# A change to a kernel

A Trainium2 kernel in raw Bass. Each change is traced through the code before it is run; then its result is given, and at the end why.

## The inputs

From the reference program:

~~~python
kernel_name = 'mk_metaformer_d1_conv_nchw768_r4_ed4381'
~~~

The reference program's inputs, by name, type and shape:

~~~text
x: float32 [8, 192, 16, 16]
L0_conv_Wq: float32 [192, 192]
L0_conv_Wk: float32 [192, 192]
L0_conv_Wv: float32 [192, 192]
L0_conv_Wo_w: float32 [192, 192]
L0_conv_Wo_b: float32 [192]
L0_conv_rel_pos_bias: float32 [12, 225]
L0_conv_rel_coords: int32 [64, 64]
L0_ffn_gate_w: float32 [192, 6]
L0_ffn_gate_b: float32 [6]
L0_ffn_w1: float32 [6, 192, 768]
L0_ffn_b1: float32 [6, 768]
L0_ffn_w2: float32 [6, 768, 192]
L0_ffn_b2: float32 [6, 192]
~~~

## The kernel

This version passes the check below. Parts that the changes do not touch are left out, as marked.

~~~python
import concourse.bass as bass
from concourse import mybir
from contextlib import ExitStack
import numpy as np
B, C, IMG = 8, 192, 16
WIN = 8
L = WIN * WIN
NH, HD = 12, 16
P = 128
N = B * IMG * IMG
NT = N // P
CH = C // 2
PAIRS = CH // (2 * HD)
# ... lines 14 to 16 left out
CAP = N + P
PADROW = E * CAP
NBLK = (2 * N + E * (P - 1)) // P
ROW = C + 2
SKIP = 1 << 20
EP = 8
PART = 3
REST = C - P
# ... lines 25 to 28 left out
DOWN0 = 4
NPART = 2 * E + NCH
HW_F = F // 2
RC = 512
# ... lines 33 to 39 stand in the diff
for _name, _w in (("ident", P), ("before", P), ("parity", 2), ("experts", 2 * E), ("region", E),
                  ("relrow", 2)):
    _at[_name] = (_n, _n + _w)
    _n += _w
NCONST = _n
def constants():
# ... lines 46 to 50 left out
    put("ident", np.eye(P))
    put("before", p[:, None] < p[None, :])
    put("parity", (p[:, None] // HD) % 2 == np.arange(2)[None, :])
    put("experts", np.tile(np.arange(E), 2)[None, :])
    put("region", (np.arange(E) * CAP)[None, :])
    put("relrow", np.stack([p, np.where(p >= 2 * P - NREL, p + NREL - P, -1)], 1))
    table = np.concatenate([np.repeat(np.arange(NBLK), E), (np.arange(E)[None, :] <= np.arange(E)[:, None]).reshape(-1),
                            np.arange(NBLK) * P]).astype(np.float32)[None, :]
    place = 2 * (p[:, None, None] + P * np.arange(NT)[None, :, None]) + np.arange(2)[None, None, :]
    places = np.concatenate([place.reshape(P, 2 * NT), np.full((P, 1), SKIP)], 1).astype(np.int32)
    return c, table, places
def program(nc, x, wqT, wkT, wvT, woT, wo_b, relT, coords, gate_w, gate_b, w1, b1, w2, b2,
# ... lines 63 to 68 left out
    made = nc.dram_tensor("made", [2 * N, C], f32, kind="Internal").ap()
    with ExitStack() as ctx:
        def sb(name, shape, dt=f32):
            return ctx.enter_context(nc.sbuf_tensor(name, shape, dt))
        def sem(name):
            return ctx.enter_context(nc.semaphore(name))
        cst = sb("cst", [P, NCONST])
        places = sb("places", [P, 2 * NT + 1], i32)
        wq, wk, wv = (sb(n, [CH, 2, C]) for n in ("wq", "wk", "wv"))
        wo = sb("wo", [CH + 1, 2, C])
        gw = sb("gw", [CH + 1, 2, EP])
        w1h, w1m, w1l = (sb(n, [P, E, F], f32r) for n in ("w1h", "w1m", "w1l"))
        w1e = sb("w1e", [REST + 2, E, F], f32r)
        w2s = sb("w2s", [P, E * FT, 2 * C], f32r)
# ... lines 83 to 94 stand in the diff
        c_all = arena[0:1, 3 * RC:3 * RC + (NBLK + E) * E + NBLK]
        split = sb("split", [P, 4 * RC], f32r)
        hTh = split[:, 0:F].rearrange("p (f t) -> p f t", f=FT)
        hTl = split[:, F:2 * F].rearrange("p (f t) -> p f t", f=FT)
        ytok = sb("ytok", [P, NT, C])
# ... lines 100 to 103 left out
        xn = xpad[:, 0:C]
        xnT = sb("xnT", [CH, 2, P])
        qT = sb("qT", [CH, 2, P])
        kbd = sb("kbd", [CH, 2, 2, 2, L])
        vbd = [sb(f"vbd{n}", [P, 2, NH // 2, 2, HD + 1]) for n in range(2)]
        soft = sb("soft", [P, 3 * NH * L])
        prob = [soft[:, n * NH * L:(n + 1) * NH * L].rearrange("p (h m) -> p h m", h=NH) for n in range(2)]
        pT = soft[:, 2 * NH * L:3 * NH * L].rearrange("p (a b) -> p a b", a=NH // 2)
        hot = [ytok[:, 4:NT, :].rearrange("p a c -> p (a c)").bitcast(bf16)[:, 0:L * L].rearrange("p (m l) -> p m l", m=L),
               soft[:, :].bitcast(bf16)[:, 0:L * L].rearrange("p (m l) -> p m l", m=L)]
        hid = pT[:, :, :].rearrange("p a b -> p (a b)")
        oT = sb("oT", [CH + 1, 2, P])
        rmax = sb("rmax", [P, NH])
        inv = sb("inv", [P, NH])
        osb = sb("osb", [P, C])
        relraw, *relrest = (osb[:, n * 2 * NH:(n + 1) * 2 * NH].rearrange("p (k h) -> p k h", k=2) for n in range(3))
        rel3 = osb[:, 6 * NH:9 * NH].bitcast(bf16).rearrange("p (k h t) -> p k h t", k=2, t=3)
        crdi = qT[0:L, 0, 0:L].bitcast(i32)
        crdf = qT[0:L, 0, L:2 * L]
        crdc = qT[0:L, 1, 0:L // 2].bitcast(bf16)
# ... lines 124 to 126 left out
        row = [[sb(f"row{n}{k}", [P, ROW]) for k in range(2)] for n in range(2)]
# ... lines 128 to 137 left out
        gates = sb("gates", [P, 2, NT])
        gtmp = sb("gtmp", [P, NT])
        tot_i, nb_i, pad_i = (sb(n, [1, E], i32) for n in ("tot_i", "nb_i", "pad_i"))
        tot_f, nb_f, last_f = (sb(n, [1, E]) for n in ("tot_f", "nb_f", "last_f"))
        tri = arena[0:1, 0:E * E].rearrange("p (a b) -> p a b", a=E)
        past, past_n = (arena[0:1, n * RC:n * RC + NBLK * E].rearrange("p (a b) -> p a b", a=NBLK) for n in (1, 2))
        exp_f, base_f, off_f = (sb(n, [1, NBLK]) for n in ("exp_f", "base_f", "off_f"))
        exp_i, off_i = (sb(n, [1, NBLK], i32) for n in ("exp_i", "off_i"))
        xh, xl, xm, xe = (split[:, 2 * F + n * P:2 * F + (n + 1) * P] for n in range(4))
# ... lines 147 to 153 stand in the diff
        bank = [ctx.enter_context(nc.psum_tensor(f"bank{n}", [P, 512], f32)) for n in range(4)]
        up_ps = ctx.enter_context(nc.psum_tensor("up_ps", [P, 4, 512], f32))
        s_ps = up_ps[:, 0:3, 0:2 * P]
        bank7 = up_ps[:, 3, :]
# ... lines 158 to 167 stand in the diff
            return up_ps[:, 2, :] if t.last() else bank[1]
        ident = cst[:, slice(*_at["ident"])]
        before = cst[:, slice(*_at["before"])]
        parity = cst[:, slice(*_at["parity"])]
        experts = cst[:, slice(*_at["experts"])].rearrange("p (k e) -> p k e", k=2)
        region = cst[:, slice(*_at["region"])]
        relrow = cst[:, slice(*_at["relrow"])]
        s_const, s_bload = sem("s_const"), sem("s_bload")
        s_crd = sem("s_crd")
        s_xin = sem("s_xin")
        s_raw1 = [sem("s_raw10"), sem("s_raw11")]
# ... lines 179 to 185 stand in the diff
        a_qk, a_exp, a_pT, a_xn, a_xl, a_row, a_o, a_v = (
            sem(n) for n in ("a_qk", "a_exp", "a_pT", "a_xn", "a_xl", "a_row", "a_o", "a_v"))
        v_max, v_sub, v_x, v_mv, v_xn, v_inv, v_o = (
            sem(n) for n in ("v_max", "v_sub", "v_x", "v_mv", "v_xn", "v_inv", "v_o"))
        v_top, v_topi, v_pick, v_cnt, v_gap = (sem(n) for n in ("v_top", "v_topi", "v_pick", "v_cnt", "v_gap"))
        v_y, v_st2, v_mv2, v_xl, v_sp, v_slot, v_seen = (
            sem(n) for n in ("v_y", "v_st2", "v_mv2", "v_xl", "v_sp", "v_slot", "v_seen"))
        g_ve, g_rs, g_ve2, g_rs2, g_dst = (sem(n) for n in ("g_ve", "g_rs", "g_ve2", "g_rs2", "g_dst"))
        s_scat = [sem("s_scat0"), sem("s_scat1")]
        p_tot, v_tab, v_gate, a_gate, s_pad = (sem(n) for n in ("p_tot", "v_tab", "v_gate", "a_gate", "s_pad"))
        s_rowin = [sem("s_rowin0"), sem("s_rowin1")]
        p_bx, p_up, p_hT, p_dn = (sem(n) for n in ("p_bx", "p_up", "p_hT", "p_dn"))
        a_hi, a_gelu, a_ylow = (sem(n) for n in ("a_hi", "a_gelu", "a_ylow"))
        v_lo, v_bxh, v_bx, v_ring, v_yrow = (sem(n) for n in ("v_lo", "v_bxh", "v_bx", "v_ring", "v_yrow"))
        s_b2, g_b2 = sem("s_b2"), sem("g_b2")
        s_made = [sem("s_made0"), sem("s_made1")]
        s_back = [sem(f"s_back{n}") for n in range(B)]
        s_table = sem("s_table")
# ... lines 204 to 210 stand in the diff
                self.pair = i + d // 2
            def there(self, ahead=0):
                return not self.fixed or 0 <= self.n + ahead < NT
            def last(self):
                return self.fixed and self.n == NT - 1
            def after(self, k):
                return not self.fixed or self.n >= k
# ... lines 218 to 229 left out
        def pad_rows(eng, first):
            eng.wait_ge(g_dst, 3)
            eng.wait_ge(v_tab, 2)
            for e in range(first, E, 2):
                at = eng.value_load(pad_i[0:1, e:e + 1], min_val=e * CAP, max_val=e * CAP + N)
                eng.dma_start(routed[bass.ds(at, P), :], xpad[:, :]).then_inc(s_pad, 16)
        @block.sync
        def _(sp):
# ... lines 238 to 244 left out
            def load_first(e):
                sp.dma_start(raw1[0][:, :], w1[bass.ds(e, 1), 0:P, :].rearrange("a p f -> (a p) f")).then_inc(s_raw1[0], 16)
            def load_rest(e):
                for n in range(2):
                    sp.dma_start(raw1[e % 2][n * REST:(n + 1) * REST, :], w1[e, P:C, :]).then_inc(s_raw1[e % 2], 16)
# ... lines 250 to 259 left out
            sp.dma_start(crdi[:, :], coords.rearrange("(a b) -> a b", a=L)).then_inc(s_crd, 16)
# ... lines 261 to 283 left out
            def slot_(i, r):
                load_x(Tile(i, r + 3))
                if r == 0 and (not isinstance(i, int) or DOWN0 + i < NCH):
                    if isinstance(i, int) and i == 0:
                        sp.wait_ge(s_lo, EARLY.index(("down", 2)) + 1)
                    elif isinstance(i, int) and i >= E + 1:
                        sp.wait_ge(s_lo, NEARLY + 2 * E + i - E)
                    else:
                        sp.wait_ge(s_lo, NEARLY + 2 * i)
                    load_down(DOWN0 + i, 0)
                if r == 1 and (not isinstance(i, int) or i + 1 < E):
                    sp.wait_ge(s_lo, NEARLY + 2 * i + 1)
                    load_first(i + 1)
# ... lines 297 to 304 left out
            sp.wait_ge(s_bias, NGRP)
# ... lines 306 to 308 left out
            for n in range(2):
                sp.wait_ge(s_scat[n], 32 * (NT // 2))
            sp.wait_ge(s_pad, 16 * (E + 1))
            sp.wait_ge(v_tab, 12)
            def load_rows(b, par):
                if not isinstance(b, int) or b >= 2:
                    sp.wait_ge(v_ring, b - 1)
                at = sp.value_load(off_i[0:1, bass.ds(b, 1)], min_val=0, max_val=PADROW)
                sp.dma_start(rowin[par][:, :], routed[bass.ds(at, P), :]).then_inc(s_rowin[par], 16)
# ... lines 318 to 333 left out
        def _(pool):
            def rstd_of(t, ready, mv_, veps_, rstd_, g_v, g_r, eps):
# ... lines 336 to 338 left out
                pool.tensor_scalar(veps_[:, :], mv_[:, 1:2], eps, None, ALU.add).then_inc(g_v, 1)
# ... lines 340 to 348 left out
            def down_lo(c, par):
                pool.tensor_tensor(w2s[:, bass.ds(c * (FT // 2), FT // 2), C:2 * C], raw2[par][:, :, :],
                                   w2s[:, bass.ds(c * (FT // 2), FT // 2), 0:C].bitcast(f32), ALU.subtract).then_inc(s_lo, 1)
# ... lines 352 to 358 left out
            def slot_(i, r):
                rstd_of(Tile(i, r - 2), v_mv2, mv2, veps2, rstd2, g_ve2, g_rs2, 1e-5)
                t = Tile(i, r - 3)
                if t.there():
                    pool.wait_ge(a_row, t.n + 1)
                    wait_apart(pool, v_slot, t.n + 1)
                    for k in range(2):
                        pool.indirect_dma_start(
                            out=routed[:, :], out_offset=bass.IndirectOffsetOnAxis(ap=slot[t.par][:, k:k + 1], axis=0),
                            in_=row[t.par][k][:, :], in_offset=None).then_inc(s_scat[t.par], 16)
                rstd_of(Tile(i, r + 2), v_mv, mv, veps, rstd, g_ve, g_rs, 1e-6)
                if r == 1 and (not isinstance(i, int) or 0 <= i < E):
                    pool.wait_ge(s_hi, NEARLY + 2 * i + 1)
                    first_lo(i)
                if r == 0 and (not isinstance(i, int) or 1 <= i and DOWN0 + i <= NCH):
                    pool.wait_ge(s_hi, NEARLY + (2 * i if not isinstance(i, int) or i <= E else E + i))
                    down_lo(DOWN0 - 1 + i, 0)
# ... lines 376 to 385 left out
            with pool.Fori(LOOP_A, E) as i:
                slot_(i, 0)
                slot_(i, 1)
            for s in range(2 * E, NT):
                slot_(s // 2, s % 2)
            pool.wait_ge(p_xn, NT)
            pool.memset(xpad[:, :], 0.0).then_inc(g_dst, 1)
            pool.wait_ge(g_dst, 1)
            pool.tensor_copy(xpad[:, C:C + 1].bitcast(i32), places[:, 2 * NT:2 * NT + 1]).then_inc(g_dst, 2)
            for s in range(NT, LAST + 1):
                slot_(s // 2, s % 2)
# ... lines 397 to 399 left out
            def add_b2(b, par):
                e = pool.value_load(exp_i[0:1, bass.ds(b, 1)], min_val=0, max_val=E - 1)
                pool.wait_ge(a_ylow, b + 1)
                pool.tensor_tensor(ylow[par][:, :], ylow[par][:, :], b2all[:, bass.ds(e * C, C)], ALU.add).then_inc(g_b2, 1)
            def store_rows(b, par):
                add_b2(b, par)
                wait_apart(pool, v_yrow, b + 1)
                pool.indirect_dma_start(
                    out=made[:, :], out_offset=bass.IndirectOffsetOnAxis(ap=dest[par][:, :], axis=0),
                    in_=yrow[par][:, 0:C], in_offset=None, bounds_check=bound, oob_is_err=False).then_inc(s_made[par], 16)
            with pool.Fori(0, NBLK // 2) as i:
                store_rows(2 * i, 0)
                store_rows(2 * i + 1, 1)
            if NBLK % 2:
                store_rows(NBLK - 1, 0)
        @block.scalar
        def _(act):
# ... lines 417 to 425 stand in the diff
                    act.wait_ge(p_v, t.n)
                for k in range(2):
                    ins = act.activation(windowed(xnT[:, k, :]), windows(bank[0][0:CH, k * P:(k + 1) * P]), ACT.Copy)
                ins.then_inc(a_xn, 1)
            def turned(t):
# ... lines 431 to 433 left out
                act.activation(pT[:, 0:3, :], banks_pT(t)[0].rearrange("p (a b) -> p a b", a=3), ACT.Copy).then_inc(a_pT, 1)
                act.activation(pT[:, 3:6, :], banks_pT(t)[1].rearrange("p (a b) -> p a b", a=3), ACT.Copy).then_inc(a_pT, 1)
# ... lines 436 to 438 left out
            def projected(t):
# ... lines 440 to 442 left out
                act.activation(qT[:, :, :], bank[2][0:CH, 0:2 * P].rearrange("p (k n) -> p k n", k=2),
                               ACT.Copy, scale=float(HD) ** -0.5)
                for h in range(2):
                    ins = act.activation(kbd[:, :, :, h, :],
                                         bank[2][0:CH, 2 * P:4 * P].rearrange("p (k w m) -> p k w m", k=2, w=2),
                                         ACT.Copy, scale=parity[0:CH, h:h + 1])
                ins.then_inc(a_qk, 1)
            def xl_flip(t):
# ... lines 451 to 453 left out
                act.activation(xlT[0:CH, :, :], bank7[0:CH, 0:2 * P].rearrange("p (k n) -> p k n", k=2),
                               ACT.Copy).then_inc(a_xl, 1)
            def o_flip(t):
# ... lines 457 to 459 left out
                for k in range(2):
                    ins = act.activation(windows(oT[0:CH, k, :]), windowed(bank_o(t)[0:CH, k * P:(k + 1) * P]), ACT.Copy)
                ins.then_inc(a_o, 1)
            def values(t):
                act.wait_ge(p_v, t.n + 1)
# ... lines 465 to 473 stand in the diff
                    act.wait_ge(s_scat[t.par], 32 * t.pair)
                act.wait_ge(v_xl, t.n + 1)
                act.activation(row[t.par][1][:, 0:C], row[t.par][0][:, 0:C], ACT.Copy).then_inc(a_row, 1)
            def slot_(i, r):
                new, soon, now, last, old = (Tile(i, r + d) for d in (2, 1, 0, -1, -2))
                if last.there():
                    turned(last)
                if now.there():
                    exponentials(now)
                if soon.there():
                    projected(soon)
                if old.there():
                    xl_flip(old)
                if last.there():
                    o_flip(last)
                if soon.there():
                    values(soon)
                if old.there():
                    second_row(old)
                if new.there():
                    xn_flip(new)
                if r == 0 and (not isinstance(i, int) or 0 <= i < E):
                    act.wait_ge(s_raw1[0], 16 * E + 16 * (i + 1))
                    act.activation(w1h[:, bass.ds(i, 1), :].rearrange("p a f -> p (a f)"), raw1[0][:, :],
                                   ACT.Copy).then_inc(s_hi, 1)
                if r == 1 and (not isinstance(i, int) or 0 <= i and DOWN0 + i < NCH):
                    act.wait_ge(s_raw2[0], 16 * DOWN0 // 2 + 16 * (i + 1))
                    down_hi(DOWN0 + i, 0)
            def down_hi(c, par):
                act.activation(w2s[:, bass.ds(c * (FT // 2), FT // 2), 0:C], raw2[par][:, :, :], ACT.Copy).then_inc(s_hi, 1)
            def early_hi(n):
                kind, m = EARLY[n]
                if kind == "rest":
                    act.wait_ge(s_raw1[m % 2], 32 * (m // 2 + 1))
                    act.activation(w1m[:, m, :], raw1[m % 2][:, :], ACT.Copy).then_inc(s_hi, 1)
# ... lines 509 to 521 stand in the diff
                early_hi(n)
            for s in range(0, 2 * LOOP_A):
                slot_(s // 2, s % 2)
            with act.Fori(LOOP_A, E) as i:
                slot_(i, 0)
                slot_(i, 1)
            for s in range(2 * E, LAST):
                slot_(s // 2, s % 2)
            pad_rows(act, 1)
            act.wait_ge(v_gap, NT)
            act.activation(gates[:, 1, :], gtmp[:, :], ACT.Exp).then_inc(a_gate, 1)
            def gelu(b):
# ... lines 534 to 536 left out
                act.activation(hid.rearrange("p (n c) -> p n c", n=2), up_ps[:, 0:2, 0:HW_F], ACT.Gelu).then_inc(a_gelu, 1)
            def hi(b):
# ... lines 539 to 541 left out
                for n in range(2):
                    act.activation(hTh[:, 3 * n:3 * n + 3, :], up_ps[:, 2 + n, 0:3 * P].rearrange("p (a b) -> p a b", a=3),
                                   ACT.Copy).then_inc(a_hi, 1)
            def ylow_(b, par):
# ... lines 546 to 548 left out
                act.activation(ylow[par][:, :], bank_y(par)[:, C:2 * C], ACT.Copy).then_inc(a_ylow, 1)
# ... lines 550 to 557 left out
            with act.Fori(1, (NBLK - 1) // 2) as i:
# ... lines 559 to 562 left out
            for b in range(B):
                act.wait_ge(p_z, 2 * b + 2)
                act.activation(oc[b], bank[2 + b % 2][0:CH, :].rearrange("p (k n) -> p k n", k=2),
                               ACT.Copy).then_inc(a_z, 1)
        @block.vector
        def _(dve):
# ... lines 569 to 572 left out
            for n in range(2):
                dve.memset(vbd[n][:, :, :, :, :], 0.0)
                for k in range(2):
                    dve.memset(row[n][k][:, C:ROW], 0.0)
            dve.memset(gw[0:CH, :, E:EP], 0.0)
            dve.memset(gw[CH:CH + 1, 1, E:EP], NEG).then_inc(s_set, 1)
# ... lines 579 to 585 stand in the diff
            dve.tensor_copy(crdc[:, :], bank[2][0:L, 0:L]).then_inc(s_cast, 1)
            dve.tensor_copy(earlier[:, :], before)
            dve.wait_ge(s_set, 1)
            for n in range(2):
                for h in range(2):
                    ins = dve.memset(vbd[n][h * L:(h + 1) * L, :, :, h, HD], 1.0)
            ins.then_inc(s_set, 1)
            def rel_part(k):
                of = relrest[k - 2] if k >= 2 else relraw
                dve.wait_ge(s_rel, 2 * k - 1)
                dve.tensor_tensor(relrest[k - 1][:, :, :], of[:, :, :], rel3[:, :, :, k - 1], ALU.subtract).then_inc(s_rel, 1)
                dve.wait_ge(s_rel, 2 * k)
                dve.tensor_copy(rel3[:, :, :, k], relrest[k - 1][:, :, :]).then_inc(s_rel, 1)
# ... lines 599 to 615 stand in the diff
                if t.after(1):
                    wait_apart(dve, v_mv, t.n)
                dve.bn_stats(st[:, :], bank[0][:, 0:C]).then_inc(v_x, 1)
                if t.after(1):
# ... lines 620 to 623 left out
            def x_normed(t):
# ... lines 625 to 627 left out
                dve.tensor_scalar(xn[:, :], bank[0][:, 0:C], mv[:, 0:1], rstd[:, 0:1],
                                  ALU.subtract, ALU.mult).then_inc(v_xn, 1)
            def soft(t):
# ... lines 631 to 633 left out
                shown = s_ps.rearrange("p j (q m) -> p j q m", q=4)
                most = rmax[:, :].rearrange("p (j q) -> p j q", j=PAIRS)
# ... lines 636 to 639 left out
                dve.tensor_tensor(prob[t.par].rearrange("p (j q) m -> p j q m", j=PAIRS), shown,
                                  most.unsqueeze(3).to_broadcast([P, PAIRS, 4, L]), ALU.subtract).then_inc(v_sub, 1)
            def rows_of(t):
# ... lines 643 to 645 left out
                dve.tensor_scalar(row[t.par][0][:, 0:C], ytok[:, bass.ds(t.n, 1), :].rearrange("p a c -> p (a c)"),
                                  mv2[:, 0:1], rstd2[:, 0:1], ALU.subtract, ALU.mult).then_inc(v_xl, 1)
            def weighed(t):
# ... lines 649 to 652 left out
                dve.reciprocal(inv[:, :], o3[:, :, HD]).then_inc(v_inv, 1)
# ... lines 654 to 656 left out
                dve.tensor_tensor(osb[:, :].rearrange("p (h d) -> p h d", h=NH), o3[:, :, 0:HD],
                                  inv[:, :].unsqueeze(2).to_broadcast([P, NH, HD]), ALU.mult).then_inc(v_o, 1)
# ... lines 659 to 661 left out
            def choose(t):
# ... lines 663 to 672 left out
                dve.tensor_tensor(pick[t.par][:, :, :], experts, topi[:, 0:2].unsqueeze(2).to_broadcast([P, 2, E]),
                                  ALU.is_equal).then_inc(v_pick, 1)
# ... lines 675 to 678 left out
                dve.tensor_tensor(cnt[t.par][:, :], pick[t.par][:, 0, :], pick[t.par][:, 1, :],
                                  ALU.add).then_inc(v_cnt, 1)
            def residual(t):
                dve.wait_ge(p_y, t.n + 1)
                yt = ytok[:, bass.ds(t.n, 1), :].rearrange("p a c -> p (a c)")
                dve.tensor_tensor(yt, bank_o(t)[:, 0:C], yt, ALU.add).then_inc(v_y, 1)
            def places_found(t):
# ... lines 686 to 688 left out
                dve.tensor_tensor(slot_p[:, :, :], pick[t.par][:, :, :],
                                  bank7[:, 0:E].unsqueeze(1).to_broadcast([P, 2, E]), ALU.mult).then_inc(v_sp, 1)
                dve.tensor_tensor(seen[:, :], seen[:, :], cnt[t.par][:, :], ALU.add).then_inc(v_seen, 1)
# ... lines 692 to 694 left out
                with nc.allow_low_precision(reason="a whole number and zeros"):
                    dve.tensor_reduce(slot[t.par][:, :], slot_p[:, :, :], AX.X, ALU.add).then_inc(v_slot, 1)
# ... lines 697 to 706 left out
            def slot_(i, r):
                new, now, last, old = Tile(i, r + 2), Tile(i, r), Tile(i, r - 1), Tile(i, r - 2)
                if now.there():
                    soft(now)
                if old.there():
                    rows_of(old)
                if new.there():
                    x_in(new)
                if last.there():
                    weighed(last)
                if new.there():
                    x_normed(new)
                if old.there():
                    places_of(old)
                    choose(old)
                if last.there():
                    residual(last)
                if old.there():
                    places_found(old)
                if last.there():
                    moments(last)
            for n in range(NSTEP):
                one_hots(n)
                if n == 1:
# ... lines 731 to 742 stand in the diff
            dve.tensor_tensor(b1parts[1], b1raw, b1parts[0].bitcast(f32), ALU.subtract).then_inc(s_parts, 1)
            for s in range(0, 2 * LOOP_A):
                slot_(s // 2, s % 2)
            with dve.Fori(LOOP_A, NCH // 2) as i:
                slot_(i, 0)
                slot_(i, 1)
            for s in range(NCH, LAST + 1):
                slot_(s // 2, s % 2)
# ... lines 751 to 757 left out
            dve.tensor_copy(pad_i[:, :], bank[0][0:1, 0:E])
            then(dve.scalar_tensor_tensor(out=tot_f[:, :], in0=bank[0][0:1, 0:E], scalar=float(P - 1), in1=region[0:1, :],
                                          op0=ALU.add, op1=ALU.subtract))
# ... lines 761 to 764 left out
            then(dve.tensor_tensor(tri[:, :, :], c_upto,
                                   nbb.to_broadcast([1, E, E]), ALU.mult))
            then(dve.tensor_reduce(last_f[:, :], tri[:, :, :], AX.X, ALU.add))
            then(dve.tensor_tensor(past[:, :, :], c_block,
                                   last_f[:, :].unsqueeze(1).to_broadcast([1, NBLK, E]), ALU.is_ge))
            then(dve.tensor_tensor(past_n[:, :, :], past[:, :, :], nbb.to_broadcast([1, NBLK, E]), ALU.mult))
            dve.tensor_reduce(exp_f[:, :], past[:, :, :], AX.X, ALU.add)
            then(dve.tensor_reduce(base_f[:, :], past_n[:, :, :], AX.X, ALU.add))
            then(dve.scalar_tensor_tensor(out=off_f[:, :], in0=base_f[:, :], scalar=-float(P), in1=c_row,
                                          op0=ALU.mult, op1=ALU.add))
# ... lines 775 to 784 left out
            def x_parts(b, par):
# ... lines 786 to 792 left out
                dve.tensor_copy(ring[:, bass.ds(b, 1)], rowin[par][:, C:C + 1].bitcast(i32)).then_inc(v_ring, 1)
# ... lines 794 to 801 left out
            def y_out(b, par, turn):
# ... lines 803 to 807 left out
                dve.tensor_tensor(yrow[par][:, 0:C], bank_y(par)[:, 0:C], ylow[par][:, :], ALU.add).then_inc(v_yrow, 1)
# ... lines 809 to 819 left out
            with dve.Fori(1, (NBLK - 3) // 2) as i:
# ... lines 821 to 825 left out
            def gated(t, k):
# ... lines 827 to 833 left out
                dve.scalar_tensor_tensor(out=z[t % 4], in0=back[:, t, k * C:(k + 1) * C], scalar=gates[:, k, t:t + 1],
                                         in1=z[t % 4] if k else ytok[:, t, :], op0=ALU.mult,
                                         op1=ALU.add).then_inc(v_z if k else v_z1, 1)
            dve.wait_ge(v_gate, 2)
            for t in range(0, NT, 2):
                for k in range(2):
                    gated(t, k)
                    gated(t + 1, k)
        @block.tensor
        def _(pe):
            def mm(o, a, b_, start=True, stop=True):
# ... lines 845 to 863 stand in the diff
                if t.after(1):
                    pe.wait_ge(a_xn, t.n)
                for k in range(2):
                    ins = pe.transpose(bank[0][:, k * CH:(k + 1) * CH], xin[:, k, :], ident[0:CH, 0:CH])
                ins.then_inc(p_x, 1)
            def xn_turn(t):
                pe.wait_ge(v_xn, t.n + 1)
                pe.wait_ge(v_x, t.n + 1)
# ... lines 872 to 889 stand in the diff
                    pe.wait_ge(v_sub, NT)
                if t.after(1) and not t.last():
                    pe.wait_ge(a_pT, 2 * t.n)
                if t.after(2) and not t.last():
# ... lines 894 to 896 left out
                for x_ in range(NH // 2):
                    o = banks_pT(t)[x_ // 3][:, (x_ % 3) * P:(x_ % 3 + 1) * P]
                    at = 4 * (x_ % PAIRS) + 2 * (x_ // PAIRS)
                    ins = pe.transpose(o, prob[t.par][:, at:at + 2, :], ident)
                ins.then_inc(p_pT, 1)
            def scores(t):
                pe.wait_ge(a_qk, t.n + 1)
                for half in range(2):
                    for w in range(2):
                        for j in range(PAIRS):
                            ins = pe.matmul(s_ps[w * L:(w + 1) * L, j, half * P:(half + 1) * P],
                                            qT[32 * j:32 * j + 32, half, w * L:(w + 1) * L],
                                            kbd[32 * j:32 * j + 32, half, w, :, :], start=False, stop=True,
                                            skip_group_check=True)
                ins.then_inc(p_s, 1)
            def project(t):
# ... lines 913 to 915 left out
                for n, w_sb in enumerate((wq, wk)):
                    for half in range(2):
                        for k in range(2):
                            ins = mm(bank[2][0:CH, (2 * n + half) * P:(2 * n + half + 1) * P],
                                     w_sb[:, k, half * CH:(half + 1) * CH], xnT[:, k, :], start=k == 0, stop=k == 1)
                ins.then_inc(p_qk, 1)
            def weigh(t):
# ... lines 923 to 926 left out
                for j in range(NH // 2):
                    for w in range(2):
                        ins = mm(bank_o(t)[w * L:(w + 1) * L, j * 2 * (HD + 1):(j + 1) * 2 * (HD + 1)],
                                 pT[:, j, w * L:(w + 1) * L], vbd[t.par][:, w, j, :, :])
                ins.then_inc(p_o, 1)
            def xl_turn(t):
# ... lines 933 to 937 left out
                for k in range(2):
                    ins = pe.transpose(bank7[0:CH, k * P:(k + 1) * P], row[t.par][0][:, k * CH:(k + 1) * CH], ident)
                ins.then_inc(p_xl, 1)
            def values(t):
                if t.after(2):
# ... lines 943 to 954 stand in the diff
                for k in range(2):
                    ins = pe.transpose(bank_o(t)[0:CH, k * P:(k + 1) * P], osb[:, k * CH:(k + 1) * CH], ident)
                ins.then_inc(p_oT, 1)
            def gate(t):
                pe.wait_ge(a_xl, t.n + 1)
                for k in range(2):
                    ins = mm(bank7[:, 0:EP], xlT[0:CH + k, k, :], gw[0:CH + k, k, :], start=k == 0, stop=k == 1)
                ins.then_inc(p_gate, 1)
            def y_of(t):
                pe.wait_ge(a_o, t.n + 1)
                for k in range(2):
                    ins = mm(bank_o(t)[:, 0:C], oT[0:CH + k, k, :], wo[0:CH + k, k, :], start=k == 0, stop=k == 1)
                ins.then_inc(p_y, 1)
            def count(t):
# ... lines 969 to 971 left out
                mm(bank7[:, 0:E], earlier[:, :], cnt[t.par][:, :], stop=False)
                mm(bank7[:, 0:E], ones[:, :], seen[:, :], start=False).then_inc(p_pos, 1)
            def slot_(i, r):
                new, soon, now, last, old = (Tile(i, r + d) for d in (2, 1, 0, -1, -2))
                if now.there():
                    scores(now)
                if last.there() and not last.last():
                    exponentials(last)
                if new.there():
                    x_turn(new)
                if soon.there():
                    project(soon)
                if last.there():
                    weigh(last)
                if old.there():
                    xl_turn(old)
                if soon.there():
# ... lines 989 to 1001 stand in the diff
                    exponentials(now)
                if old.there():
                    count(old)
            pe.wait_ge(s_const, 16 * 3)
            pe.wait_ge(s_cast, 1)
            pe.transpose(bank[2][0:L, 0:L], crdf[:, :], ident[0:L, 0:L]).then_inc(p_crd, 1)
            pe.wait_ge(s_cast, 2)
            spread(0)
            spread(1)
            x_turn(Tile(0, 0))
            spread(2)
            pe.wait_ge(s_rel, 5)
            pe.wait_ge(s_set, 2)
            for n in range(NSTEP):
                gather(n)
                if n + 3 < NSTEP:
# ... lines 1018 to 1032 stand in the diff
            def expert(b):
                return pe.value_load(exp_i[0:1, bass.ds(b, 1)], min_val=0, max_val=E - 1)
            def rows_in(b, par, done):
                pe.wait_ge(s_rowin[par], done)
                if not isinstance(b, int) or b >= 1:
                    pe.wait_ge(v_bx, b)
                pe.transpose(bank[0][:, 0:P], rowin[par][:, 0:P], ident)
                ins = pe.transpose(bank[0][0:REST, P:2 * P], rowin[par][:, P:C], ident)
                ins.then_inc(p_bx, 1)
            def up(b, e):
# ... lines 1043 to 1046 left out
                for n in range(2):
                    for k, (part, w_sb, rows) in enumerate(products):
                        w_e = w_sb[0:rows, :, :].rearrange("p a f -> p (a f)")[:, bass.ds(e * F + n * HW_F, HW_F)]
                        ins = mm(up_ps[:, n, 0:HW_F], part[0:rows, :], w_e, start=k == 0, stop=k == len(products) - 1)
                ins.then_inc(p_up, 1)
            def hidT(b):
# ... lines 1053 to 1055 left out
                for f in range(FT):
                    ins = pe.transpose(up_ps[:, 2 + f // 3, (f % 3) * P:(f % 3 + 1) * P], hid[:, f * P:(f + 1) * P], ident)
                ins.then_inc(p_hT, 1)
            def down(b, par, e):
                if not isinstance(b, int) or b >= 2:
                    pe.wait_ge(v_yrow, b - 1)
                at2 = e * (FT * 2 * C)
# ... lines 1063 to 1118 left out
~~~

## The check

Each version is built for the chip and then run in the instruction-level simulator with its race detector on. The run must end, and the outputs must be finite and agree with the reference within bounds. A version can fail by a data race, a semaphore race, a deadlock, NaN or inf, wrong values, a read of memory that it has not written, or a refusal by the build. The simulator fills memory that was never written with NaN and refuses most reads of bytes that still belong to an earlier tile.

## Change 1, to the kernel above

~~~diff
--- before.py
+++ after.py
@@ -33,7 +33,8 @@
 NSTEP = L * L // RC
 MS = RC // L
 GM = 14
-NGRP = -(-L // GM)
+MP = L // 2
+NGRP = -(-MP // GM)
 NLOAD = 9
 _at = {}
 _n = 0
@@ -83,12 +84,11 @@
         b2all = sb("b2all", [P, E * C])
         raw1 = [sb(f"raw1_{n}", [P, F]) for n in range(2)]
         raw2 = [sb(f"raw2_{n}", [P, FT // 2, C]) for n in range(2)]
-        bias = sb("bias", [P, PART, NH, L], bf16)
-        eye = sb("eye", [P, P], bf16)
+        bias = sb("bias", [P, PART, NH, MP], bf16)
+        twice = sb("twice", [P, P], bf16)
         ones = sb("ones", [P, P], bf16)
         earlier = sb("earlier", [P, P], bf16)
         arena = sb("arena", [P, 4 * RC])
-        crdb = arena[:, :].bitcast(bf16)[:, 0:L * L]
         c_block = arena[0:1, 3 * RC:3 * RC + NBLK * E].rearrange("p (a b) -> p a b", a=NBLK)
         c_upto = arena[0:1, 3 * RC + NBLK * E:3 * RC + NBLK * E + E * E].rearrange("p (a b) -> p a b", a=E)
         c_row = arena[0:1, 3 * RC + (NBLK + E) * E:3 * RC + (NBLK + E) * E + NBLK]
@@ -147,7 +147,7 @@
         ylow = [prob[n][:, 6:9, :].rearrange("p a b -> p (a b)") for n in range(2)]
         ring = sb("ring", [P, NBLK], i32)
         dest = [sb(f"dest{n}", [P, 1], i32) for n in range(2)]
-        free = [arena[:, n * 4 * P:(n + 1) * 4 * P] for n in range(4)] + [bias[:, :, :, :].bitcast(f32).rearrange("p t a b -> p (t a b)"), hid, raw1[0], raw1[1]]
+        free = [arena[:, n * 4 * P:(n + 1) * 4 * P] for n in range(4)] + [bias[:, :, :, :].bitcast(f32).rearrange("p t a b -> p (t a b)")[:, 0:4 * P], hid, raw1[0], raw1[1]]
         oc = [part[0:CH, 0:4 * P].rearrange("p (k n) -> p k n", k=2) for part in free]
         back = w2s[:, 0:NT, :].bitcast(f32)
         z = [prob[n % 2][:, n // 2 * 3:n // 2 * 3 + 3, :].rearrange("p a b -> p (a b)") for n in range(4)]
@@ -158,10 +158,8 @@
         def banks_pT(t):
             a, b = (up_ps[:, 0, :], up_ps[:, 1, :]) if t.last() else (bank7, bank[3])
             return a[:, 0:3 * P], b[:, 0:3 * P]
-        def gathered(m):
-            g = m // GM
-            at = up_ps[:, g, :] if g < 4 else bank[1][:, :]
-            return at[:, m % GM * 3 * NH:(m % GM + 1) * 3 * NH]
+        def gathered(q):
+            return up_ps[:, q // GM, q % GM * PART * NH:(q % GM + 1) * PART * NH]
         def bank_y(par):
             return bank[1 + 2 * par]
         def bank_o(t):
@@ -179,7 +177,7 @@
         s_raw2 = [sem("s_raw20"), sem("s_raw21")]
         s_set, s_rel, s_apart = sem("s_set"), sem("s_rel"), sem("s_apart")
         s_parts, s_rows = sem("s_parts"), sem("s_rows")
-        s_cast, p_crd, p_bc, a_bc, s_hot, p_gat, s_bias = (sem(n) for n in ("s_cast", "p_crd", "p_bc", "a_bc", "s_hot", "p_gat", "s_bias"))
+        s_cast, p_crd, p_bc, s_hot, p_gat, s_bias = (sem(n) for n in ("s_cast", "p_crd", "p_bc", "s_hot", "p_gat", "s_bias"))
         s_hi, s_lo = sem("s_hi"), sem("s_lo")
         (p_x, p_xn, p_qk, p_v, p_s, p_pT, p_o, p_oT, p_y, p_xl, p_gate, p_pos) = (
             sem(n) for n in ("p_x", "p_xn", "p_qk", "p_v", "p_s", "p_pT", "p_o", "p_oT", "p_y", "p_xl", "p_gate", "p_pos"))
@@ -204,7 +202,7 @@
         v_z1, v_z, p_z, a_z = (sem(n) for n in ("v_z1", "v_z", "p_z", "a_z"))
         s_out = sem("s_out")
         FIRST, LAST = -2, NT + 2
-        LOOP_A, LOOP_B = 2, NT // 2 - 1
+        LOOP_A = 2
         class Tile:
             def __init__(self, i, d):
                 self.n, self.par, self.fixed = 2 * i + d, d % 2, isinstance(i, int)
@@ -417,9 +415,6 @@
             act.dma_start(cst[:, :], const_d).then_inc(s_const, 16)
             for k, a in enumerate((0, NREL - P)):
                 act.dma_start(relraw[:, k, :], relT[a:a + P, :]).then_inc(s_const, 16)
-            def spread(n):
-                act.wait_ge(p_bc, n + 1)
-                act.activation(crdb[:, n * RC:(n + 1) * RC], bank[2 + n % 2][:, :], ACT.Copy).then_inc(a_bc, 1)
             def xn_flip(t):
                 act.wait_ge(p_xn, t.n + 1)
                 if t.after(1):
@@ -465,9 +460,10 @@
                 if t.after(2):
                     act.wait_ge(p_o, t.n - 1)
                 for h in range(2):
-                    half = slice(h * L, (h + 1) * L)
-                    ins = act.activation(vbd[t.par][half, :, :, h, 0:HD],
-                                         bank[3][half, 0:C].rearrange("p (w j d) -> p w j d", w=2, d=HD), ACT.Copy)
+                    for w in range(2):
+                        ins = act.activation(
+                            vbd[t.par][h * L:(h + 1) * L, w, :, h, 0:HD],
+                            bank[3][w * L:(w + 1) * L, 0:C].rearrange("p (j h d) -> p j h d", h=2, d=HD)[:, :, h, :], ACT.Copy)
                 ins.then_inc(a_v, 1)
             def second_row(t):
                 if t.after(2):
@@ -509,13 +505,10 @@
                 else:
                     act.wait_ge(s_raw2[m % 2], 16 * (m // 2 + 1))
                     down_hi(m, m % 2)
-            for n in range(NSTEP):
-                spread(n)
-                if n == 5:
-                    xn_flip(Tile(0, 0))
-                if n >= 3:
-                    early_hi(n - 3)
-            for n in range(5, 8):
+            for n in range(3):
+                early_hi(n)
+            xn_flip(Tile(0, 0))
+            for n in range(3, 8):
                 early_hi(n)
             slot_(-1, 1)
             for n in range(8, NEARLY):
@@ -579,7 +572,8 @@
             dve.wait_ge(s_crd, 16)
             dve.tensor_copy(crdf[:, :], crdi[:, :]).then_inc(s_cast, 1)
             dve.wait_ge(s_const, 16 * 3)
-            dve.tensor_copy(eye[:, :], ident)
+            for w in range(2):
+                dve.tensor_tensor(twice[:, w * L:(w + 1) * L], ident[:, 0:L], ident[:, L:P], ALU.add)
             dve.tensor_scalar(seen[:, :], experts[:, 0, :], float(CAP // P), None, ALU.mult)
             dve.tensor_copy(rel3[:, :, :, 0], relraw[:, :, :]).then_inc(s_rel, 1)
             dve.wait_ge(p_crd, 1)
@@ -599,17 +593,16 @@
             rel_part(1)
             rel_part(2)
             def one_hots(n):
-                dve.wait_ge(a_bc, n + 1)
+                dve.wait_ge(p_bc, n + 1)
                 for k in range(2):
                     ins = dve.tensor_scalar(hot[k][:, n * MS:(n + 1) * MS, :].rearrange("p m l -> p (m l)"),
-                                            crdb[:, n * RC:(n + 1) * RC], relrow[:, k:k + 1], None, ALU.is_equal)
+                                            bank[2 + n % 2][:, :], relrow[:, k:k + 1], None, ALU.is_equal)
                 ins.then_inc(s_hot, 1)
             def bias_of(g):
-                a, b = g * GM, min(L, (g + 1) * GM)
-                at = up_ps[:, g, :] if g < 4 else bank[1][:, :]
+                a, b = g * GM, min(MP, (g + 1) * GM)
                 dve.wait_ge(p_gat, g + 1)
-                dve.tensor_copy(bias[:, :, :, a:b].rearrange("p t h m -> p m h t"),
-                                at[:, 0:(b - a) * PART * NH].rearrange("p (m h t) -> p m h t", h=NH, t=PART)).then_inc(s_bias, 1)
+                dve.tensor_copy(bias[:, :, :, a:b],
+                                up_ps[:, g, 0:(b - a) * PART * NH].rearrange("p (m h t) -> p t h m", h=NH, t=PART)).then_inc(s_bias, 1)
             def x_in(t):
                 dve.wait_ge(p_x, t.n + 1)
                 dve.tensor_copy(ytok[:, bass.ds(t.n, 1), :].rearrange("p a c -> p (a c)"), bank[0][:, 0:C])
@@ -731,12 +724,10 @@
                     x_in(Tile(0, 0))
                 if n == 4:
                     x_normed(Tile(0, 0))
+            for g in range(NGRP):
+                bias_of(g)
             x_in(Tile(0, 1))
-            for g in range(2):
-                bias_of(g)
             x_normed(Tile(0, 1))
-            for g in range(2, NGRP):
-                bias_of(g)
             dve.wait_ge(s_bload, 16 * NLOAD)
             dve.tensor_copy(b1parts[0], b1raw).then_inc(s_parts, 1)
             dve.wait_ge(s_parts, 1)
@@ -845,19 +836,18 @@
                 return pe.matmul(o, a, b_, start=start, stop=stop)
             def spread(n):
                 if n >= 2:
-                    pe.wait_ge(a_bc, n - 1)
+                    pe.wait_ge(s_hot, n - 1)
                 for q in range(MS):
                     ins = mm(bank[2 + n % 2][:, q * L:(q + 1) * L],
-                             eye[0:L, n * MS + q:n * MS + q + 1].to_broadcast([L, P]), crdc[:, :])
+                             twice[0:L, n * MS + q:n * MS + q + 1].to_broadcast([L, P]), crdc[:, :])
                 ins.then_inc(p_bc, 1)
             def gather(n):
                 pe.wait_ge(s_hot, n + 1)
-                for m in range(n * MS, (n + 1) * MS):
+                for q in range(n * MS // 2, (n + 1) * MS // 2):
                     for k in range(2):
-                        for w in range(2):
-                            ins = mm(gathered(m)[w * L:(w + 1) * L, :], hot[k][:, m, :],
-                                     rel3[:, k, :, :].rearrange("p h t -> p (h t)"), start=k == 0, stop=k == 1)
-                    if m % GM == GM - 1 or m == L - 1:
+                        ins = mm(gathered(q), hot[k][:, 2 * q:2 * q + 2, :].rearrange("p m l -> p (m l)"),
+                                 rel3[:, k, :, :].rearrange("p h t -> p (h t)"), start=k == 0, stop=k == 1)
+                    if q % GM == GM - 1 or q == MP - 1:
                         ins.then_inc(p_gat, 1)
             def x_turn(t):
                 pe.wait_ge(s_xin, 16 * (t.n + 1))
@@ -872,18 +862,20 @@
                 for k in range(2):
                     ins = pe.transpose(bank[0][0:CH, k * P:(k + 1) * P], xn[:, k * CH:(k + 1) * CH], ident)
                 ins.then_inc(p_xn, 1)
-            def position(t, part):
+            def position(t):
                 if not t.there():
                     return
                 if t.fixed and t.n == 0:
                     pe.wait_ge(s_bias, NGRP)
                 if t.after(1):
                     pe.wait_ge(v_sub, t.n)
-                for j in part:
-                    for of in range(PART):
-                        mm(s_ps[:, j, :], eye[:, :],
-                           bias[:, of, :, :].rearrange("p (k j h) m -> p k j (h m)", k=2, j=PAIRS)[:, :, j, :],
-                           start=of == 0, stop=of == PART - 1)
+                for of in range(PART):
+                    for n, j in enumerate((0, 1, 2, 0, 1, 2)):
+                        odd = n % 2
+                        half = slice(odd * L, (odd + 1) * L)
+                        mm(s_ps[:, j, :].rearrange("p (q m two) -> p two q m", two=2, m=MP)[:, odd, :, :], twice[half, :],
+                           bias[half, of, :, :].rearrange("p (k j h) m -> p j k h m", k=2, j=PAIRS)[:, j, :, :, :],
+                           start=of == 0 and n < PAIRS, stop=of == PART - 1 and n >= PAIRS)
             def exponentials(t):
                 pe.wait_ge(a_exp, t.n + 1)
                 if t.last():
@@ -943,12 +935,8 @@
                     pe.wait_ge(a_pT, 2 * t.n - 2)
                 elif t.n == 1:
                     pe.wait_ge(a_v, 1)
-                for w in range(2):
-                    for k in range(2):
-                        for h in range(2):
-                            ins = mm(bank[3][h * L:(h + 1) * L, w * CH:(w + 1) * CH], xnT[:, k, w * L:(w + 1) * L],
-                                     wv[:, k, :].rearrange("p (j h d) -> p h j d", h=2, d=HD)[:, h, :, :],
-                                     start=k == 0, stop=k == 1)
+                for k in range(2):
+                    ins = mm(bank[3][:, 0:C], xnT[:, k, :], wv[:, k, :], start=k == 0, stop=k == 1)
                 ins.then_inc(p_v, 1)
             def o_turn(t):
                 pe.wait_ge(v_o, t.n + 1)
@@ -989,13 +977,11 @@
                     values(soon)
                 if last.there():
                     o_turn(last)
-                position(soon, range(1))
                 if old.there():
                     gate(old)
-                position(soon, range(1, 2))
                 if last.there():
                     y_of(last)
-                position(soon, range(2, PAIRS))
+                position(soon)
                 if new.there():
                     xn_turn(new)
                 if now.last():
@@ -1018,15 +1004,10 @@
                     spread(n + 3)
                 if n == 3:
                     xn_turn(Tile(0, 0))
-            pe.wait_ge(a_bc, NSTEP)
+            pe.wait_ge(s_hot, NSTEP)
             pe.wait_ge(s_bload, 16 * NLOAD)
             slot_(-1, 1)
-            for s in range(0, 2 * LOOP_A):
-                slot_(s // 2, s % 2)
-            with pe.Fori(LOOP_A, LOOP_B) as i:
-                slot_(i, 0)
-                slot_(i, 1)
-            for s in range(2 * LOOP_B, LAST):
+            for s in range(0, LAST):
                 slot_(s // 2, s % 2)
             pe.wait_ge(v_seen, NT)
             mm(bank[0][:, 0:E], ones[:, :], seen[:, :]).then_inc(p_tot, 1)
~~~

### Trace

**Step 1. Inventory, in diff order.**
- `MP = L // 2` = 32, and `NGRP` = ceil(32/14) = 3 (was 5).
- `bias` shrinks to [128, 3, 12, 32]; `eye` becomes `twice`; `crdb` in `arena` goes.
- The `bias` part of `free` is cut to 4*P floats.
- `gathered(q)` uses only `up_ps`. Semaphore `a_bc` and `LOOP_B` go.
- Act: `spread` goes, `values` copies in four pieces, and the early order changes.
- DVE: `twice` is built, `one_hots` reads PSUM, and `bias_of` is reshaped and moved before `x_in(Tile(0, 1))`.
- PE: `spread` waits on `s_hot`; `gather` goes by pairs; `position` uses half-row products with stepped output; `values` is two matmuls; `position` is called once; the loop is unrolled.

**Step 2. `twice` and `spread`.** For w = 0 and 1, `twice[:, w*L:(w+1)*L]` gets `ident[:, 0:L] + ident[:, L:P]`, so twice[p, c] = 1 when p mod 64 = c mod 64. Both inputs lie in `cst` and start at partition 0, so the Vector quadrant hazard does not arise. `spread` takes `twice[0:L, n*MS+q]`, column 0 to 63, which is the identity column that `eye` gave. Is it written in time? `spread(0)` follows `pe.wait_ge(s_cast, 2)`. The increment to 2 is on the `crdc` copy, later in the DVE queue than both writes, with two DVE operations and a wait on `p_crd` between. That closes it.

**Step 3. Banks 2 and 3 in the early phase.** `one_hots(n)` waits `p_bc >= n + 1` and reads `bank[2 + n % 2]`.
- n = 0: bank 2 after spread(0).
- `spread(2)` waits `s_hot >= 1`, so both comparisons of one_hots(0) are done; the increment sits on the k = 1 instruction.
- n = 5: `spread(5)`, issued after gather(2), waits `s_hot >= 4`, hence one_hots(3) has left bank 3.
- n = 7: waits 6, hence one_hots(5).

The first user of bank 2 afterwards, `project(Tile 0)`, follows `pe.wait_ge(s_hot, NSTEP)` = 8. PE writes one bank while DVE reads the other, so there is no collision. The operand is one PSUM tensor plus an SBUF [P,1] scalar, which is legal. Writes to `crdc` through its alias `qT` come only after `p_qk`, behind all spreads in PE order.

**Step 4. Can the early phase block?** PE issues spread 0, 1, x_turn(0), spread 2, then gather(n) and spread(n+3). After n = 3 it runs `xn_turn(Tile(0,0))`, which needs `v_xn` 1. DVE gives that after one_hots(4), which needs `p_bc` 5 from spread(4), issued at n = 1. Spread(6), ahead of xn_turn, needs `s_hot` 5, also from one_hots(4). No cycle. Act runs early_hi(0..2) and then xn_flip(0); early_hi(2) formerly followed the flip. Its loads are issued by SP in left-out lines. `x_turn(Tile(0, 0))` needs nothing from Act but the constant loads that Act starts first, so p_x reaches 1 regardless; whether SP puts the third load behind a later x load is not printed.

**Step 5. `gather`.** MS = 8, so n = 0 gives q = 0..3, n = 3 gives 12..15, and n = 7 gives 28..31. The stationary operand is hot[k] for m = 2q and 2q+1, 128 columns, so output partition = (m mod 2)*64 + l. Output columns for q = 13 are 468:504, inside bank 0; q = 14 starts bank 1 and q = 31 is in bank 2 at 108:144. `p_gat` rises at q = 13, 27, 31: three times, equal to NGRP. Each k = 0 clears the bank's bits and k = 1 adds on its own columns; finished columns keep their data. `bias_of(g)` waits for g + 1, when PE has left bank g. Group 2 copies 4 values of m. The (m h t) read becomes t, h, m, matching `bias[:, :, :, a:b]`.

**Step 6. DVE order around slot(-1, 1).** DVE now does all three `bias_of` and then x_in(1). PE's `slot_(-1, 1)` does x_turn(1), project(0), values(0), `position(0)` waiting `s_bias` 3, then xn_turn(1). The three increments depend only on gathers already issued, so this does not lock. `hot[1]` shares bytes with `soft`; the first `prob` write follows scores(0), behind all gathers in the PE queue.

**Step 7. `position`, values.** For odd = 0, `twice[0:64, :]` copies bias row l to output rows l and 64 + l; the moving operand holds even m. Output columns are q*64 + 2*m + odd. For odd = 1, rows 64..127 hold odd m. Order n = 0..5 gives (j, odd) = (0,0), (1,1), (2,0), (0,1), (1,0), (2,1): all six pairs. The moving dims k, h, m give 2*2*32 = 128 elements, as do the output's 4*32, and q = (k h) agrees with `kbd` per half. Both operands start at the same partition, 0 or 64.

**Step 8. `position`, written bits.** Does start on only the first three lose or double anything? For j = 0, n = 0 clears the whole bank and sets the even columns. n = 3 has start False; the PSUM page of the Trainium skill says a stepped output sets bits only on its addressed columns, so odd columns are clear and get overwritten. Parts 1 and 2 add. After that all 256 columns are set, and `scores` adds with start False. Remaining doubt: `mm` leaves the group check on, and stop falls only on the odd or even half in n >= 3. Start and stop pair up per bank; how the check counts within a bank is not shown.

**Step 9. Row tiles.** The same page warns that different row tiles writing one bank and quadrant together collide. Bank 0 gets rows 0-63 at n = 0 and rows 64-127 at n = 3. Between them, n = 2 reuses rows 0-63, so it follows n = 0's streaming, and matmuls start in program order. n = 3 to the next n = 0: n = 5 reuses rows 64-127. n = 4 (bank 1, low) to the next n = 1 (high): the next n = 0 is low. n = 5 to the next n = 2: the next n = 1 is high. Neighbours always use different banks, which closes the concern as far as order allows.

**Step 10. `values`.** `bank[3][w*L+m, c]` now holds token m of window w for all channels. Act copies columns (j h d) at h from rows w*L to `vbd[h*L.., w, :, h, 0:HD]`, which is [64, 6, 16] on both sides. Rows 64 to rows 0 is a shift between an operand's start partitions, each side stepping dim 0. `a_v` is on the last of four; N = 192 fits the bank.

**Step 11. Slots and unrolling.** `position(soon)` now waits `v_sub` after `y_of(last)`. `y_of` needs `a_o`, and Act reaches that after exponentials(now), fed by scores(now) at the slot's head. Gate still waits `a_xl`. Unrolled s = 0..17 covers tiles to 15 at LAST = 18; `after`, `there` and `last` give a fixed middle tile (n = 8) what they gave a loop tile.

**Step 12. Tail.** `bias` as float is 576 per partition, cut to 512, which `oc` needs. Space shrinks. No printed line still names `a_bc`, `eye`, `crdb` or `LOOP_B`.

**Step 13. Weighing.** No printed line yields a fault. The riskiest access is the stepped, partly unstarted accumulation in `position`, closed by `start=of == 0 and n < PAIRS` with the bank-wide clear. The residual risk is the group check and the left-out SP order. The forecast is a pass.

Verdict before the run: it passes the check (chance of passing: 79 in 100).

### Result

The version failed with a data race.

~~~text
PsumBankConflict: PSUM bank conflict (core 0): PE WRITE(up_ps) and the earlier PE WRITE(up_ps) both use PSUM bank 4, partitions 0-31, and nothing orders them: the earlier instruction is PE instruction #146 and engine PE is only synchronized with PE instructions through #133. PSUM collision: two Tensor Engine matmuls from different row tiles (stationary operands at SBUF partitions 0 and 64, tiling mode 64x128) write the same PSUM bank quadrant (partitions 0-127 and 0-127) without ordering. The PE array runs different row tiles of one tiling mode concurrently; on trn2 this is NRT error 1004 (PSUM_COLLISION) at 4 or more fp32 columns per matmul and silently wrong sums at 1-2 columns.
Prior Instruction I-2451 :  PE Matmult wait:S[s_bias]>=3 out=[dt.float32@up_ps_set:[[2048, 128], [2, 128]]] in=[dt.bfloat16@bias_set:[[1152, 64], [192, 2], [1, 64]], dt.bfloat16@twice_set:[[128, 64], [1, 128]]] start_tensor_calc=True stop_tensor_calc=False tile_size=(64, 128) tile_position=(0, 0) 
Current Instruction I-2454 :  PE Matmult out=[dt.float32@up_ps_set+1:[[2048, 128], [2, 128]]] in=[dt.bfloat16@bias_set+73728:[[1152, 64], [192, 2], [1, 64]], dt.bfloat16@twice_set+8192:[[128, 64], [1, 128]]] start_tensor_calc=False stop_tensor_calc=False tile_size=(64, 128) tile_position=(64, 0) 
~~~

## Trying a fix

Step 9 paired the row tiles and then trusted start order. The message refutes that: I-2451 (`n = 0`, `tile_position=(0, 0)`) and I-2454 (`n = 3`, `(64, 0)`) both write bank 4, the bank of `s_ps[:, 0, :]`, unordered. A repair needs one row tile.

~~~diff
--- before.py
+++ after.py
@@ -86,5 +86,5 @@
         raw2 = [sb(f"raw2_{n}", [P, FT // 2, C]) for n in range(2)]
         bias = sb("bias", [P, PART, NH, MP], bf16)
-        twice = sb("twice", [P, P], bf16)
+        twice = sb("twice", [P, 2 * P], bf16)
         ones = sb("ones", [P, P], bf16)
         earlier = sb("earlier", [P, P], bf16)
@@ -574,5 +574,6 @@
             dve.wait_ge(s_const, 16 * 3)
             for w in range(2):
-                dve.tensor_tensor(twice[:, w * L:(w + 1) * L], ident[:, 0:L], ident[:, L:P], ALU.add)
+                for odd in range(2):
+                    dve.tensor_copy(twice[:, odd * P + w * L:odd * P + (w + 1) * L], ident[:, odd * L:(odd + 1) * L])
             dve.tensor_scalar(seen[:, :], experts[:, 0, :], float(CAP // P), None, ALU.mult)
             dve.tensor_copy(rel3[:, :, :, 0], relraw[:, :, :]).then_inc(s_rel, 1)
@@ -873,7 +874,7 @@
                     for n, j in enumerate((0, 1, 2, 0, 1, 2)):
                         odd = n % 2
-                        half = slice(odd * L, (odd + 1) * L)
-                        mm(s_ps[:, j, :].rearrange("p (q m two) -> p two q m", two=2, m=MP)[:, odd, :, :], twice[half, :],
-                           bias[half, of, :, :].rearrange("p (k j h) m -> p j k h m", k=2, j=PAIRS)[:, j, :, :, :],
+                        mm(s_ps[:, j, :].rearrange("p (q m two) -> p two q m", two=2, m=MP)[:, odd, :, :],
+                           twice[:, odd * P:(odd + 1) * P],
+                           bias[:, of, :, :].rearrange("p (k j h) m -> p j k h m", k=2, j=PAIRS)[:, j, :, :, :],
                            start=of == 0 and n < PAIRS, stop=of == PART - 1 and n >= PAIRS)
             def exponentials(t):
~~~

Every product in `position` now contracts all 128 rows, so no two row tiles meet in a bank. `ident[:, 0:L]` is zero below row 64 and `ident[:, L:P]` above it, so each stationary half picks one half of the fully written `bias`. Columns 0 to 63 of `twice` still serve `spread`. `twice` grows by 256 bytes per partition, while `bias` had shrunk by 2304. The stepped, partly unstarted accumulation and later slots remain unproved, which holds the chance down. Chance of passing: 84 in 100.

The patched version passed the check.

The pass confirms that one row tile over all 128 rows cures the fault without adding a wait; the patched version was not run on a chip. "A repair needs one row tile" was too strict: a semaphore wait between the two row tiles' writes to a bank would also have ordered them. The half-size `bias`, the stepped output and the rest of the change stay. What it gives up is the 64-row tiles: half the rows of each product now meet zeros in `twice`. Step 8's accumulation by written bits also passed, with the group check on.

## Why change 1 failed

The rule is on the PSUM page of the Trainium skill: matmuls from different row tiles of one tiling mode must not write the same bank and quadrant unless software synchronises them. Queue order is not enough there.

Before the change, `mm(s_ps[:, j, :], eye[:, :], ...)` contracted all 128 partitions of `bias`, so every write to a bank in `position` came from the same row tile.

The chip's outcome is unclear (not run). Each matmul has 128 columns, above the 4 at which overlap raises the error. The two intervening matmuls may separate the writes in time, but they do not synchronise them.

The trace in hindsight. Step 9 went wrong. It named the right pair and the right warning, then closed on "matmuls start in program order" and "Neighbours always use different banks". The TensorE page of the Trainium skill says that different row groups run concurrently, with starts about 4 ns apart. It also says that matmuls complete in order, but the PSUM page still asks for software synchronisation between row tiles, and spacing by bank is not a synchronisation. The loop over (0, 1, 2, 0, 1, 2), with `half` at 0 or 64 and no `wait_ge` inside it, showed the unordered pair.

Step 13 then ranked the stepped accumulation as the riskiest access instead of the row tiles. Its "No printed line yields a fault" is false. Step 8's doubt over the group check did not come true: the patched version keeps the same `start` and `stop` and passes. It also keeps the direct PSUM read of Step 3 and the new `values` of Step 10.

To carry over. When a change splits a full-height matmul into operands that start at different partitions, here 0 and 64, check whether two of the row tiles write the same PSUM bank and quadrant. A semaphore wait between them, a separate bank for each row tile, or a full-height stationary operand with zeros in the unwanted rows closes that; unrelated matmuls in between do not.
